# A change to a kernel

A Trainium2 kernel in raw Bass. Each change is traced through the code before it is run; then its result is given, and at the end why.

## The inputs

From the reference program:

~~~python
kernel_name = 'mk_macaron_d1_jaxref_r4_7a5e9a'
_drawn_inputs = setup_inputs
def setup_inputs(seed: int=0):
    np.random.seed(seed)
    _w = jnp.asarray
    def _L0_attn_setup():
        import jax, jax.numpy as jnp
        import numpy as np
        DIM = 256
        NUM_HEADS = 16
        DIM_HEAD = DIM // NUM_HEADS
        def _softmax(logits, axis=-1):
            logits = logits - jnp.max(logits, axis=axis, keepdims=True)
            e = jnp.exp(logits)
            return e / jnp.sum(e, axis=axis, keepdims=True)
        key = jax.random.key(seed)
        kx, kq, kk, kv, ko = jax.random.split(key, 5)
        s = 1.0 / np.sqrt(DIM)
        return {'x': jax.random.normal(kx, (4, 512, DIM), dtype=jnp.float32), 'Wq': jax.random.uniform(kq, (DIM, DIM), jnp.float32, -s, s), 'Wk': jax.random.uniform(kk, (DIM, DIM), jnp.float32, -s, s), 'Wv': jax.random.uniform(kv, (DIM, DIM), jnp.float32, -s, s), 'Wo': jax.random.uniform(ko, (DIM, DIM), jnp.float32, -s, s)}
    _L0_attn_in = _L0_attn_setup()
    def _L0_ffn_setup():
        import jax, jax.numpy as jnp
        import numpy as np
        BLOCK = 16
        _GRID = jnp.array([0.0, 0.5, 1.0, 1.5, 2.0, 3.0, 4.0, 6.0], dtype=jnp.float32)
        _MID = jnp.array([0.25, 0.75, 1.25, 1.75, 2.5, 3.5, 5.0], dtype=jnp.float32)
        def fp4_quant_dequant(x):
            shape = x.shape
            xb = x.reshape(shape[:-1] + (shape[-1] // BLOCK, BLOCK))
            scale = jnp.max(jnp.abs(xb), axis=-1, keepdims=True) / 6.0
            scale = jnp.maximum(scale, jnp.float32(1e-12))
            xn = xb / scale
            idx = jnp.searchsorted(_MID, jnp.abs(xn))
            q = _GRID[idx] * jnp.sign(xn) * scale
            return q.reshape(shape)
        def fp4_linear(x, w):
            xq = fp4_quant_dequant(x)
            wq = fp4_quant_dequant(w)
            return jnp.einsum('bsk,nk->bsn', xq, wq)
        key = jax.random.key(seed)
        k1, k2, k3, k4 = jax.random.split(key, 4)
        H, I = (256, 704)
        x = jax.random.normal(k1, (4, 1024, H), dtype=jnp.float32)
        w_gate = jax.random.normal(k2, (I, H), dtype=jnp.float32) * 0.02
        w_up = jax.random.normal(k3, (I, H), dtype=jnp.float32) * 0.02
        w_down = jax.random.normal(k4, (H, I), dtype=jnp.float32) * 0.02
        return {'x': x, 'w_gate': w_gate, 'w_up': w_up, 'w_down': w_down}
    _L0_ffn_in = _L0_ffn_setup()
    _d = {'L0_attn_x': _L0_attn_in['x'], 'L0_attn_Wq': _L0_attn_in['Wq'], 'L0_attn_Wk': _L0_attn_in['Wk'], 'L0_attn_Wv': _L0_attn_in['Wv'], 'L0_attn_Wo': _L0_attn_in['Wo'], 'L0_ffn_w_gate': _L0_ffn_in['w_gate'], 'L0_ffn_w_up': _L0_ffn_in['w_up'], 'L0_ffn_w_down': _L0_ffn_in['w_down']}
    _x0 = _d['L0_attn_x']
    _d['L0_attn_x'] = jax.random.normal(jax.random.fold_in(jax.random.key(seed), 1), (8, 1024, 256), dtype=_x0.dtype)
    del _x0
    return _d
def setup_inputs(seed=0):
    import zlib
    import numpy as np
    out = dict(_drawn_inputs(seed))
    spreads = {}
    factors = {'L0_attn_Wq': 5.036, 'L0_attn_Wk': 4.892}
    for name, (base, spread) in spreads.items():
        noise = np.random.default_rng([zlib.crc32(name.encode()), seed]).standard_normal(out[name].shape)
        drawn = base * np.exp(spread * noise) if base else spread * noise
        out[name] = jnp.asarray(drawn.astype(out[name].dtype))
    for name, factor in factors.items():
        out[name] = (out[name] * factor).astype(out[name].dtype)
    return out
~~~

## The kernel

This version passes the check below. Parts that the changes do not touch are left out, as marked.

~~~python
import numpy as np
import concourse.bass as bass
from concourse import mybir
from contextlib import ExitStack
F32 = mybir.dt.float32
BF16 = mybir.dt.bfloat16
F32R = mybir.dt.float32r
U32 = mybir.dt.uint32
ALU = mybir.AluOpType
ACT = mybir.ActivationFunctionType
AX = mybir.AxisListType
P = 128
BATCH, SEQ, DIM = 8, 1024, 256
HIDDEN = 704
HEADS, DH = 16, 16
ROWS = BATCH * SEQ
TILES = ROWS // P
SEQ_TILES = SEQ // P
KD = DIM // P
KH = -(-HIDDEN // P)
LAST_H = HIDDEN - (KH - 1) * P
# ... lines 22 to 24 left out
CHUNK = 512
# ... lines 26 to 32 left out
GROUP = 4
GROUPS = HEADS // GROUP
# ... lines 35 to 48 left out
def build(nc, x_in, wq_in, wk_in, wv_in, wo_in, wg_in, wu_in, wd_in, y_out):
    V, S, G, T = nc.vector, nc.scalar, nc.gpsimd, nc.tensor
    top = ExitStack()
    with top:
        def sem(name):
            return top.enter_context(nc.semaphore(name))
        def sb(ctx, name, shape, dt):
            return ctx.enter_context(nc.sbuf_tensor(name, shape, dt))
        gu_ps = top.enter_context(nc.psum_tensor("gu_ps", [P, 3, CHUNK], F32))
        xd_ps = top.enter_context(nc.psum_tensor("xd_ps", [P, CHUNK], F32))
        hT_ps = top.enter_context(nc.psum_tensor("hT_ps", [P, 2, CHUNK], F32))
        av_ps = top.enter_context(nc.psum_tensor("av_ps", [P, 2, CHUNK], F32))
        bank = [gu_ps[:, 0, :], gu_ps[:, 1, :], gu_ps[:, 2, :], xd_ps[:, :]]
        wide = [hT_ps[:, :, :], av_ps[:, :, :]]
        xs = sb(top, "xs", [P, TILES, DIM], F32)
        def split_weight(ctx, name, shape):
            return [sb(ctx, f"{name}_{part}", shape, F32R) for part in ("hi", "lo")]
        wguT = split_weight(top, "wguT", [P, KD, 2 * HIDDEN])
        wdT = split_weight(top, "wdT", [P, KH - 1, DIM])
        assert 2 * LAST_H == P
        wdT_last, wdT_last_hi = (sb(top, n, [P, DIM], F32R) for n in ("wdT_last", "wdT_last_hi"))
        woT = split_weight(top, "woT", [P, KD, DIM])
        ident = sb(top, "ident", [P, P], F32)
        neg_ident = sb(top, "neg_ident", [P, P], F32R)
        ident_bf = sb(top, "ident_bf", [P, P], BF16)
        mask_qk = sb(top, "mask_qk", [P, CHUNK], F32)
        mask_kq = sb(top, "mask_kq", [P, P], BF16)
        minus_half = sb(top, "minus_half", [P, 4], F32)
        eps_tile = sb(top, "eps_tile", [P, 4], F32)
        def group_buffers(ctx, r):
# ... lines 79 to 84 stand in the diff
        v_ones = nc.dram_tensor("v_ones", [TILES, P, HEADS, VCOLS], F32, kind="Internal").ap()
        max_rows = nc.dram_tensor("max_rows", [BATCH * GROUPS, 2, GROUP * SEQ], BF16, kind="Internal").ap()
        attn_cols = nc.dram_tensor("attn_cols", [DIM, ROWS], F32, kind="Internal").ap()
        o_all = nc.dram_tensor("o_all", [BATCH * GROUPS, 2, P, CHUNK], F32, kind="Internal").ap()
        o_rows, inverse_all = (nc.dram_tensor(n, [BATCH * GROUPS, 2 * GROUP, DH, CHUNK], F32, kind="Internal").ap()
                               for n in ("o_rows", "inverse_all"))
        sum_rows = nc.dram_tensor("sum_rows", [BATCH * GROUPS, 2, GROUP, CHUNK], F32, kind="Internal").ap()
        inverse_rows = nc.dram_tensor("inverse_rows", [BATCH * GROUPS, 2 * GROUP, CHUNK], F32, kind="Internal").ap()
        x_view = x_in.rearrange("b (t p) d -> p (b t) d", p=P)
        y_view = y_out.rearrange("b (t p) d -> p (b t) d", p=P)
        x_loaded = [sem(f"x_loaded{i}") for i in range(BATCH)]
        with ExitStack() as ctx:
            raw = [sb(ctx, "raw_gate", [P, KH, DIM], F32), sb(ctx, "raw_up", [P, KH, DIM], F32),
                   sb(ctx, "raw_down", [P, KD, KH * P], F32)]
            raw_qkvo = sb(ctx, "raw_qkvo", [P, 4, KD, DIM], F32)
            WN = KH * DIM
            amax, neg_scale, dscale, rec = (sb(ctx, f"w_{n}", [P, 3, WN // BLK], F32)
                                            for n in ("amax", "neg_scale", "dscale", "rec"))
            vv = sb(ctx, "w_v", [P, 3, WN], F32)
            mm = sb(ctx, "w_magic", [P, WN], F32)
            uu = sb(ctx, "w_u", [P, WN], F32)
# ... lines 106 to 118 left out
            for w in range(2):
                for k in range(KD):
                    for n in range(KH):
                        rows = P if n < KH - 1 else LAST_H
# ... lines 123 to 136 left out
            with nc.Block() as block:
                @block.sync
                def _(sp):
# ... lines 140 to 151 left out
                    for b in range(BATCH):
                        t = slice(b * SEQ_TILES, (b + 1) * SEQ_TILES)
                        sp.dma_start(xs[:, t, :], x_view[:, t, :]).then_inc(x_loaded[b], 16)
                @block.gpsimd
                def _(pool):
# ... lines 157 to 164 left out
                    G.affine_select(out=mask_qk[:], in_=mask_qk[:], compare_op=ALU.is_ge, fill=MASKED, base=CHUNK - P,
                                    pattern=[[-1, CHUNK]], channel_multiplier=1).then_inc(consts, 1)
# ... lines 167 to 187 left out
                def _(dve):
# ... lines 189 to 208 left out
                    def fp4(w):
# ... lines 210 to 217 left out
                        V.tensor_tensor(u, m, v, ALU.add).then_inc(w_step, 1)
                        dve.wait_ge(w_step, steps + 3)
                        V.tensor_tensor(v, m, u, ALU.subtract).then_inc(w_fp4, 1)
# ... lines 221 to 229 left out
                def _(pe):
# ... lines 231 to 243 left out
                    def less_high(q):
                        pe.wait_ge(w_hi, q + 1)
                        for slot, (_, _, dst, cols, rows, _) in enumerate(fours[q]):
                            last = T.matmul(place(q, slot, cols, rows), neg_ident[0:cols, 0:cols], dst[0], start=False,
# ... lines 248 to 256 left out
                def _(act):
                    def copy(q, part, ready, copied):
                        act.wait_ge(ready, q + 1)
                        for slot, (_, _, dst, cols, rows, low) in enumerate(fours[q]):
                            last = S.copy(dst[part], place(q, slot, cols, rows)[low if part else slice(0, cols), :])
                        last.then_inc(copied, 1)
                    for q in range(len(fours)):
                        copy(q, 0, w_tp, w_hi)
                        if q:
                            copy(q - 1, 1, w_rest, w_lo)
                    copy(len(fours) - 1, 1, w_rest, w_lo)
                    act.wait_ge(w_lo, len(fours))
# ... lines 269 to 360 stand in the diff
        ffn_sem = {n: sem(f"ffn_{n}") for n in names}
        def feed_forward(phase, store, begin=None, end=None):
            base = phase * TILES
            s = ffn_sem
            AHEAD, BEHIND = 6, 3
            BOTH = ("dscale", "nscale", "rec")
            with ExitStack() as ctx:
                begin = begin(ctx) if begin else {}
                end = end or {}
                def tmp(name, shape, dt=F32):
                    return sb(ctx, f"ffn{phase}_{name}", shape, dt)
# ... lines 372 to 375 left out
                u_z, g_z, xq = (tmp(n, [P, DIM]) for n in ("u_z", "g_z", "xq"))
                z, v_z = (tmp(n, [P, 2, DIM]) for n in ("z", "v_z"))
# ... lines 378 to 382 left out
                xT = [tmp(f"xT_{part}", [P, 2, KD * P], F32R) for part in ("hi", "lo")]
                hT = [tmp(f"hT_{part}", [P, KH * P], F32R) for part in ("hi", "lo")]
                gu_flat = gu_ps[:, :, :].rearrange("p a c -> p (a c)")
                gate_ps, up_ps = gu_flat[:, 0:HIDDEN], gu_flat[:, HIDDEN:2 * HIDDEN]
                av_flat = av_ps[:, :, :].rearrange("p a c -> p (a c)")
                av_h, av_z = av_flat[:, 0:HIDDEN], av_flat[:, HIDDEN:HIDDEN + DIM]
                hT_flat = hT_ps[:, :, :].rearrange("p a c -> p (a c)")[:, 0:KH * P]
                xT_ps, down_ps = xd_ps[:, 0:DIM], xd_ps[:, DIM:2 * DIM]
                GU_BANKS = [slice(a, min(a + CHUNK, 2 * HIDDEN)) for a in range(0, 2 * HIDDEN, CHUNK)]
                def x_tile(i):
                    return flat(xs[:, bass.ds(i, 1), :])
                def ok(i):
                    return not isinstance(i, int) or 0 <= i < TILES
                def done(eng, name, i):
                    before = (base + 1) if name not in BOTH else phase * (TILES + 4) + 5
                    if isinstance(i, int):
                        i = min(i, TILES - 1)
                        if i + before <= 0:
                            return
                    eng.wait_ge(s[name], i + before)
# ... lines 403 to 409 stand in the diff
                        step(i, i % 2)
                    if each:
                        each(None)
                    with eng.Fori(0, (last - first) // unroll) as it:
                        for n in range(unroll):
                            step(it * unroll + (first + n), n % 2)
                    for i in range(last, TILES + BEHIND):
                        step(i, i % 2)
                        if name in end and i in (TILES - 2, TILES):
                            if name == "tensor" and i == TILES:
                                done(eng, "h", TILES - 1)
                            c = -2 if i < TILES else -1
                            end[name](eng, c, c % 2, c // 2)
                with nc.Block() as block:
                    @block.vector
                    def _(dve):
                        def step(i, par):
                            if ok(i - 3):
                                done(dve, "hT_hi", i - 3)
                                done(dve, "down", i - 4)
                                V.tensor_tensor(hT[1][:], hT_flat, hT[0][:].bitcast(F32),
                                                ALU.subtract).then_inc(s["hT_lo"], 1)
# ... lines 432 to 449 left out
                            if ok(i + 3):
                                done(dve, "av_h", i - 1)
                                done(dve, "av_z", i + 3)
                                V.scalar_tensor_tensor(out=u_z[:], in0=av_z, scalar=MAGIC_FLOOR, in1=v_z[:, 1 - par, :],
                                                       op0=ALU.max, op1=ALU.add).then_inc(s["u_z"], 1)
                            if ok(i - 1):
                                done(dve, "av_h", i - 1)
                                done(dve, "av_z", i + 3)
                                V.scalar_tensor_tensor(out=u_h[:], in0=av_h, scalar=MAGIC_FLOOR, in1=v_h[:, 1 - par, :],
                                                       op0=ALU.max, op1=ALU.add).then_inc(s["u_h"], 1)
                            if ok(i - 3):
                                done(dve, "down", i - 3)
                                V.scalar_tensor_tensor(out=x_tile(i - 3), in0=down_ps, scalar=0.5,
                                                       in1=x_tile(i - 3), op0=ALU.mult,
                                                       op1=ALU.add).then_inc(s["resid"], 1)
# ... lines 465 to 470 left out
                            if ok(i - 1):
                                done(dve, "u_h", i - 1)
                                done(dve, "hq", i - 2)
                                V.scalar_tensor_tensor(out=g_h[:], in0=av_h, scalar=MAGIC_FLOOR, in1=u_h[:],
                                                       op0=ALU.max, op1=ALU.subtract).then_inc(s["g_h"], 1)
                            if ok(i + 3):
                                done(dve, "u_z", i + 3)
                                done(dve, "xq", i + 2)
                                V.scalar_tensor_tensor(out=g_z[:], in0=av_z, scalar=MAGIC_FLOOR, in1=u_z[:],
                                                       op0=ALU.max, op1=ALU.subtract).then_inc(s["g_z"], 1)
# ... lines 481 to 483 left out
                            if ok(i + 2):
                                done(dve, "xT_hi", i + 2)
                                V.tensor_tensor(xT[1][:, par, :], xT_ps, xT[0][:, par, :].bitcast(F32),
                                                ALU.subtract).then_inc(s["xT_lo"], 1)
                            if ok(i + 6):
                                V.bn_aggr(aggr[:], stats[:]).then_inc(s["aggr"], 1)
                        def other_batches(i):
# ... lines 491 to 493 left out
                            elif (i + AHEAD) % SEQ_TILES == 0:
                                dve.wait_ge(x_loaded[(i + AHEAD) // SEQ_TILES], 16)
                        steps("vector", dve, step, other_batches if phase == 0 else None)
                    @block.gpsimd
                    def _(pool):
                        def step(i, par):
# ... lines 500 to 512 left out
                            if ok(i + 5):
                                done(pool, "aggr", i + 5)
                                done(pool, "z", i + 4)
                                G.tensor_tensor(eps_var[:], aggr[:, 1:2], eps_tile[:, 0:1],
                                                ALU.add).then_inc(s["eps"], 1)
# ... lines 518 to 551 left out
                    def _(act):
                        def step(i, par):
                            if ok(i):
                                done(act, "h", i - 1)
                                done(act, "gate", i)
                                S.activation(silu[:], gate_ps, ACT.Silu).then_inc(s["silu"], 1)
                            if ok(i - 1):
                                done(act, "g_h", i - 2)
                                done(act, "g_z", i + 2)
                                done(act, "v_h", i - 1)
                                S.activation(av_h.bitcast(F32R), v_h[:, 1 - par, :], ACT.Abs,
                                             scale=MAGIC_SCALE).then_inc(s["av_h"], 1)
                            if ok(i + 3):
                                done(act, "g_h", i - 2)
                                done(act, "g_z", i + 2)
                                done(act, "v_z", i + 3)
                                S.activation(av_z.bitcast(F32R), v_z[:, 1 - par, :], ACT.Abs,
                                             scale=MAGIC_SCALE).then_inc(s["av_z"], 1)
                            if ok(i + 5):
                                done(act, "v_z", i + 3)
                                done(act, "shift", i + 5)
                                S.activation(z[:, 1 - par, :], x_tile(i + 5), ACT.Identity, bias=shift[:],
                                             scale=rstd[:]).then_inc(s["z"], 1)
                            if ok(i + 2):
                                done(act, "up", i)
                                done(act, "xT", i + 2)
                                S.copy(xT[0][:, par, :], xT_ps).then_inc(s["xT_hi"], 1)
                            if ok(i - 2):
                                done(act, "down", i - 3)
                                done(act, "hT_lo", i - 3)
                                done(act, "hT", i - 2)
                                S.copy(hT[0][:], hT_flat).then_inc(s["hT_hi"], 1)
                        steps("scalar", act, step)
                    @block.tensor
                    def _(pe):
# ... lines 587 to 593 left out
                        def step(i, par):
                            if ok(i):
                                done(pe, "xT_lo", i)
                                done(pe, "silu", i - 1)
                                up_project(0, par)
                            if ok(i + 1):
                                done(pe, "resid", i - 4)
                                done(pe, "xT_lo", i)
                                done(pe, "xq", i + 1)
                                for k in range(KD):
                                    last = T.transpose(xT_ps[:, k * P:(k + 1) * P], xq[:, k * P:(k + 1) * P],
                                                       ident[:])
                                last.then_inc(s["xT"], 1)
                            if ok(i):
                                done(pe, "h", i - 1)
                                up_project(1, par).then_inc(s["gate"], 1)
                                up_project(2, par).then_inc(s["up"], 1)
                            if ok(i - 3):
                                done(pe, "resid", i - 4)
                                done(pe, "xT_hi", i + 1)
                                done(pe, "xT_lo", i + 1)
                                done(pe, "hT_lo", i - 3)
                                for k in range(KH - 1):
                                    for n, (x, w) in enumerate(passes(hT, wdT)):
                                        T.matmul(down_ps, x[:, k * P:(k + 1) * P], w[:, k, :],
                                                 start=k == 0 and n == 0, stop=False)
                                T.matmul(down_ps, hT[0][:, (KH - 1) * P:KH * P], wdT_last[:, :], start=False, stop=False)
                                T.matmul(down_ps, hT[1][:, (KH - 1) * P:KH * P], wdT_last_hi[:, :], start=False,
                                         stop=True).then_inc(s["down"], 1)
                            if ok(i - 2):
                                done(pe, "hT_lo", i - 3)
                                done(pe, "hq", i - 2)
                                for k in range(KH):
                                    last = T.matmul(hT_flat[:, k * P:(k + 1) * P], hq[:, k * P:(k + 1) * P], ident[:],
                                                    is_transpose=True, start=k % 4 == 0, stop=True, skip_group_check=True)
                                last.then_inc(s["hT"], 1)
                        steps("tensor", pe, step)
# ... lines 631 to 639 stand in the diff
                                             xs[:, bass.ds(it * 2, 2), :]).then_inc(s["stored"], 16)
                            sp.wait_ge(s["stored"], 16 * (TILES // 2))
        att_sem = {n: sem(f"att_{n}") for n in
                   ("cleared smax masked reduced mx mT m_hi m_lo m_stored scoresA scoresB probsA probsB diag taken causal pv "
                    "o_sb o_sent sums o_packed inverse inverse_sent inverse_spread o_loaded ao filled").split()}
        stack_loaded = [sem(f"stack_loaded{r}") for r in range(RING)]
        max_loaded = [sem(f"max_loaded{r}") for r in range(RING)]
        ao_stored = sem("ao_stored")
        LOADS = 6 + 6 + 1
        def fill(sp, b, g):
            r = g % RING
            qs, ks, vs = ring[r]
            cols = bass.ds(b * SEQ, SEQ)
# ... lines 653 to 655 left out
            for part, times in ((0, 3), (1, 2), (2, 1)):
                for n in range(times):
                    sp.dma_start(qs[at:at + DH, :, :], q[part]).then_inc(stack_loaded[r], 16)
                    sp.dma_start(ks[at:at + DH, :, :], k[n]).then_inc(stack_loaded[r], 16)
                    at += DH
            sp.dma_start(vs[:, :, :, :].rearrange("p t h d -> p t (h d)"),
                         v_ones[bass.ds(b * SEQ_TILES, SEQ_TILES), :, g * GROUP:(g + 1) * GROUP, :]
# ... lines 663 to 667 left out
        CT = CHUNK // P
        CHUNKS = ROWS // CHUNK
# ... lines 670 to 678 left out
        def qkv_done(eng, name, c):
            if isinstance(c, int) and c < 0:
                return
            eng.wait_ge(qkv_sem[name], c + 1)
        def qkv_part_done(eng, name, c, j, per):
            if isinstance(c, int) and c < 0:
                return
            eng.wait_ge(qkv_sem[name], c * per + (j + 1))
# ... lines 687 to 690 left out
        def qkv_vector(dve, c, par, turn):
            s = qkv_sem
            parts, rest = (out_buffers.get(n) for n in ("parts", "rest"))
            def rests(js):
                for j in js:
                    qkv_part_done(dve, "lo", c - 2, j, 4)
                    qkv_part_done(dve, "hi", c, j, 4)
                    V.tensor_tensor(rest[:, par, j, :], qk_ps[j][:, :], parts[:, par, j, 0, :],
                                    ALU.subtract).then_inc(s["rest"], 1)
# ... lines 700 to 728 left out
        def qkv_gpsimd(pool, c, par, turn):
            s = qkv_sem
            parts, rest = (out_buffers.get(n) for n in ("parts", "rest"))
            if has_chunk(c + 2):
                qkv_done(pool, "aggr", c + 2)
                G.tensor_tensor(eps_var[:], aggr[:, :, 1:2].rearrange("p t o -> p (t o)"),
                                eps_tile[:, :], ALU.add).then_inc(s["eps"], 1)
# ... lines 736 to 739 left out
            if has_chunk(c):
                for j in range(4):
                    qkv_part_done(pool, "mid", c, j, 4)
                    G.tensor_tensor(parts[:, par, j, 2, :], rest[:, par, j, :], parts[:, par, j, 1, :],
                                    ALU.subtract).then_inc(s["lo"], 1)
# ... lines 745 to 779 left out
        def qkv_scalar(act, c, par, turn):
            s = qkv_sem
            parts, rest, vst = (out_buffers.get(n) for n in ("parts", "rest", "vst"))
            def highs(js):
                for j in js:
                    qkv_part_done(act, "qk", c, j, 4)
                    S.copy(parts[:, par, j, 0, :], qk_ps[j][:, :]).then_inc(s["hi"], 1)
            if has_chunk(c):
                if not (isinstance(c, int) and c < 2):
                    act.wait_ge(parts_out[par], turn * 64)
                    act.wait_ge(v_out[par], turn * 16)
# ... lines 791 to 796 left out
            if has_chunk(c):
                for j in range(2):
                    qkv_part_done(act, "rest", c, j, 4)
                    S.copy(parts[:, par, j, 1, :], rest[:, par, j, :]).then_inc(s["mid"], 1)
                highs((2, 3))
                for j in range(2, 4):
                    qkv_part_done(act, "rest", c, j, 4)
                    S.copy(parts[:, par, j, 1, :], rest[:, par, j, :]).then_inc(s["mid"], 1)
# ... lines 805 to 809 left out
        def qkv_stored(eng):
            for par in range(2):
                eng.wait_ge(v_out[par], 16 * (CHUNKS // 2))
                eng.wait_ge(parts_out[par], 64 * (CHUNKS // 2))
        qkv_steps = {"vector": qkv_vector, "gpsimd": qkv_gpsimd, "tensor": qkv_tensor, "scalar": qkv_scalar}
        def project_qkv():
            s = qkv_sem
            with ExitStack() as ctx:
# ... lines 818 to 821 left out
                def chunks(eng, step, halfway=None):
                    pairs = CHUNKS // 2 - 2
                    for c in range(2):
                        step(c, c % 2, c // 2)
                    for first, end in ((0, pairs // 2), (pairs // 2, pairs)):
                        if first and halfway:
                            halfway()
                        with eng.Fori(first, end) as it:
                            for par in range(2):
                                step(it * 2 + (2 + par), par, it + 1)
                    for c in range(CHUNKS - 2, CHUNKS):
                        step(c, c % 2, c // 2)
                with nc.Block() as block:
# ... lines 835 to 849 left out
                    def _(sp):
                        def step(c, par, turn):
                            if not has_chunk(c):
                                return
                            for j in range(4):
                                qkv_part_done(sp, "lo", c, j, 4)
                                m = (j % 2) * P
                                sp.dma_start(qk_parts[j // 2][:, m:m + P, bass.ds(c * CHUNK, CHUNK)]
                                             .rearrange("a p c -> p a c"), parts[:, par, j, :, :]
                                             ).then_inc(parts_out[par], 16)
                            qkv_done(sp, "v_sb", c * 2 + 1)
                            sp.dma_start(v_ones[bass.ds(c * CT, CT), :, :, :].rearrange("t p h d -> p t (h d)"),
                                         vst[:, par, :, :, :].rearrange("p t h d -> p t (h d)")
                                         ).then_inc(v_out[par], 16)
                        def fill_first():
                            for par in range(2):
                                sp.wait_ge(v_out[par], 16 * ((CHUNKS // 2 - 2) // 2))
                                sp.wait_ge(parts_out[par], 64 * ((CHUNKS // 2 - 2) // 2))
                            fill(sp, 0, 0)
                        chunks(sp, step, fill_first)
        def attention():
            s = att_sem
            NG = BATCH * GROUPS
            STEPS = [[(0, 0)], [(0, 3), (0, 1)], [(0, 2)], [(1, 0)], [(1, 4)], [(1, 1)], [(1, 7), (1, 5)], [(1, 2)],
                     [(1, 6)], [(1, 3)]]
            NS = len(STEPS)
# ... lines 876 to 925 left out
            o_group = sb(top, "o_group", [P, CHUNK], F32)
            o_inverse = sb(top, "o_inverse", [P, CHUNK], F32)
            LAST = (BATCH - 1, GROUPS - 1)
            def before(b, g):
                if g:
                    return b, g - 1
                return (b - 1, GROUPS - 1) if b else None
            def once(eng, name, n, k):
                value = n + k
                if isinstance(value, int) and value <= 0:
                    return
                eng.wait_ge(s[name], value)
            def load_sums(sp, b, g):
                n = b * GROUPS + g
                sp.wait_ge(s["o_sent"], min(64 * (n + 1) + 32, 64 * BATCH * GROUPS))
                once(sp, "inverse", n, 0)
                sp.dma_start(sums[:, :], sum_rows[n, :, :, :].rearrange("j h (q c) -> (j h q) c", c=PER_ROW)
# ... lines 943 to 961 stand in the diff
            def send_out(sp, b, g):
                n = b * GROUPS + g
                once(sp, "ao", n, 1)
                for j in range(2):
                    at = b * SEQ + j * CHUNK
                    sp.dma_start(attn_cols[g * GROUP * DH:(g + 1) * GROUP * DH, at:at + CHUNK],
                                 o_group[j * GROUP * DH:(j + 1) * GROUP * DH, :]).then_inc(ao_stored, 16)
            def divide(pool, b, g):
                n = b * GROUPS + g
                pool.wait_ge(s["o_loaded"], 32 * (n + 1))
                G.tensor_tensor(o_group[:, :], o_group[:, :], o_inverse[:, :], ALU.mult).then_inc(s["ao"], 1)
            def one_over(dve, b, g):
                n = b * GROUPS + g
# ... lines 975 to 978 left out
            with ExitStack() as ctx:
                part_max = sb(ctx, "part_max", [P, GROUP, SEQ_TILES, 2], F32)
                row_max = sb(ctx, "row_max", [P, GROUP * SEQ_TILES], F32)
                mT = sb(ctx, "mT", [GROUP * SEQ_TILES, 2, P], BF16)
# ... lines 983 to 999 left out
                with nc.Block() as block:
                    @block.sync
                    def _(sp):
                        def send_half(b, g, j):
                            n = b * GROUPS + g
                            once(sp, "o_sb", n * 2 + j, 1)
# ... lines 1006 to 1010 left out
                        def group(b, g, last):
                            n = b * GROUPS + g
                            prev, nxt = before(b, g), later(b, g, 3, last)
                            if prev:
                                send_half(*prev, 1)
                            if nxt:
                                once(sp, "pv", n * NS, 0)
                                fill(sp, *nxt)
                            if prev and before(*prev):
                                send_out(sp, *before(*prev))
                            send_half(b, g, 0)
# ... lines 1022 to 1029 stand in the diff
                        eng.wait_ge(stack_loaded[g % RING], b * (16 * LOADS) + 16 * LOADS)
                    @block.tensor
                    def _(pe):
                        def bank_free(b, g, e):
                            e -= BANKS
                            while True:
                                if e < 0:
                                    prev = before(b, g)
                                    if prev is None:
                                        once(pe, "reduced", 0, NU + EARLY)
                                        once(pe, "m_lo", 0, 1)
                                        return
                                    (b, g), e = prev, e + NE
                                last = isinstance(b, int) and b == BATCH - 1
                                kind, *which = ENTRIES[e]
                                n = b * GROUPS + g
                                if kind == "unit" and later(b, g, which[0], last):
                                    once(pe, "reduced", (n + which[0]) * NU, which[1] + 1)
                                    return
                                if kind == "turn_max" and later(b, g, 1, last):
                                    once(pe, "m_lo", n + 1, 1)
# ... lines 1051 to 1061 left out
                        def turn_max(b, g, ps):
                            once(pe, "mx", b * GROUPS + g, 1)
                            T.transpose(ps[0:GROUP * SEQ_TILES, 0:P], row_max[:], ident[:]).then_inc(s["mT"], 1)
# ... lines 1065 to 1081 left out
                        def values(b, g, i):
# ... lines 1083 to 1097 left out
                            mm.then_inc(s["pv"], 1)
# ... lines 1099 to 1113 left out
                        def group(b, g, last):
                            prev = before(b, g)
# ... lines 1116 to 1138 left out
                    def _(act):
                        act.wait_ge(s["cleared"], 2)
                        def m_hi(b, g, ps):
# ... lines 1142 to 1145 left out
                            S.copy(mT[:, 0, :], ps[0:GROUP * SEQ_TILES, 0:P]).then_inc(s["m_hi"], 1)
# ... lines 1147 to 1156 left out
                        def copy_out(b, g, j):
# ... lines 1158 to 1161 left out
                            S.copy(o_sb[:, :], o_ps[:, :]).then_inc(s["o_sb"], 1)
# ... lines 1163 to 1165 left out
                        def group(b, g, last):
                            n = b * GROUPS + g
                            prev, nxt = before(b, g), later(b, g, 1, last)
# ... lines 1169 to 1198 left out
                    def _(pool):
                        for r in range(RING):
                            if r == 2:
                                qkv_stored(pool)
                            G.memset(ring[r][1][STACK:STACK_MAX, :, :], -1.0).then_inc(s["filled"], 1)
# ... lines 1204 to 1221 left out
                    def _(dve):
# ... lines 1223 to 1225 left out
                        def reduce_unit(b, g, u, ps):
# ... lines 1227 to 1231 left out
                            if per == GROUP:
                                out = ps[:, :].rearrange("p (h w) -> p h w", h=per)
                                V.tensor_tensor(out, out, mask_qk[:, CHUNK - w:CHUNK].unsqueeze(1)
                                                .broadcast_to([P, per, w]), ALU.add).then_inc(s["masked"], 1)
# ... lines 1236 to 1255 left out
                        def m_lo(b, g, ps):
                            n = b * GROUPS + g
                            once(dve, "m_hi", n, 1)
                            V.tensor_tensor(mT[:, 1, :], ps[0:GROUP * SEQ_TILES, 0:P], mT[:, 0, :],
                                            ALU.subtract).then_inc(s["m_lo"], 1)
# ... lines 1261 to 1267 left out
                        def group(b, g, last):
                            prev, nxt = before(b, g), later(b, g, 1, last)
                            for i in range(NS):
# ... lines 1271 to 1273 left out
                                    finish_max(*nxt)
                                for of, u, ps in units[:1]:
                                    reduce_unit(*of, u, ps)
                                if i == MAX_STEP + 1 and nxt:
                                    m_lo(*nxt, max_bank)
                                for of, u, ps in units[1:]:
                                    reduce_unit(*of, u, ps)
# ... lines 1281 to 1288 stand in the diff
        until_qkv.close()
        last_group = attention()
        feed_forward(1, store=True, begin=lambda ctx: output_projection(ctx, last_group))
_INS = ["L0_attn_x", "L0_attn_Wq", "L0_attn_Wk", "L0_attn_Wv", "L0_attn_Wo", "L0_ffn_w_gate", "L0_ffn_w_up",
        "L0_ffn_w_down"]
def kernel(**inputs):
    import numpy as _np
# ... lines 1296 to 1309 left out
~~~

## The check

Each version is built for the chip and then run in the instruction-level simulator with its race detector on. The run must end, and the outputs must be finite and agree with the reference within bounds. A version can fail by a data race, a semaphore race, a deadlock, NaN or inf, wrong values, a read of memory that it has not written, or a refusal by the build. The simulator fills memory that was never written with NaN and refuses most reads of bytes that still belong to an earlier tile. The race detector takes semaphore waits and drains, with what follows from them, as order. Queue order serves between TensorE's matmuls and transposes, except in the row-tile case below; on another engine it does not order a compute instruction's write after an earlier compute instruction's read, whatever the distance. It also counts as data races, when nothing orders them, two engines on one PSUM bank and 32-partition quadrant, reads included; two matmuls from different row tiles of one tiling mode into one bank and quadrant; and two Pool instructions in which different Q7 cores both read or both write the same 16 partitions, the cores being counted from each operand's start partition. A wait on an engine's compute instruction covers its earlier compute instructions. Most reads of SBUF or PSUM bytes last written under another tensor's name are refused, padding included.

## Change 1, to the kernel above

~~~diff
--- before.py
+++ after.py
@@ -79,6 +79,8 @@
             return (sb(ctx, f"q_stack{r}", [P, GROUP, SEQ], BF16), sb(ctx, f"k_stack{r}", [P, GROUP, SEQ], BF16),
                     sb(ctx, f"v_group{r}", [P, SEQ_TILES, GROUP, VCOLS], F32))
         ring = [group_buffers(top, 0)]
+        attn_in = [ring[0][r // 2][:, :, :].bitcast(F32).rearrange("p h t -> p (h t)")[:, r % 2 * KD * CHUNK:(r % 2 + 1) * KD * CHUNK]
+                   .rearrange("p (k c) -> p k c", k=KD) for r in range(4)]
         until_qkv = top.enter_context(ExitStack())
         wqkvT = split_weight(until_qkv, "wqkvT", [P, 3, KD, DIM])
         qk_parts = [nc.dram_tensor(f"{n}_parts", [3, DIM, ROWS], BF16, kind="Internal").ap() for n in "qk"]
@@ -269,92 +271,76 @@
                     S.copy(wdT_last_hi[0:LAST_H, :], wdT_last[0:LAST_H, :].bitcast(F32))
         out_sem = {n: sem(f"out_{n}") for n in "aT_hi aT_lo proj resid".split()}
         A_RING = 4
+        OUT_CHUNKS = ROWS // CHUNK
+        OUT_FIRST = 10
+        OUT_PARTS = OUT_CHUNKS - OUT_FIRST + 3
         a_loaded = [sem(f"a_loaded{i}") for i in range(A_RING)]
+        def out_done(eng, name, c):
+            if c >= 0:
+                eng.wait_ge(out_sem[name], c + 1)
+        def load_out(sp, c):
+            out_done(sp, "aT_lo", c - A_RING)
+            sp.dma_start(attn_in[c % A_RING], attn_cols[:, c * CHUNK:(c + 1) * CHUNK]
+                         .rearrange("(k p) c -> p k c", p=P)).then_inc(a_loaded[c % A_RING], 16)
         def output_projection(ctx, last_group):
             s = out_sem
             CT = CHUNK // P
-            CHUNKS = ROWS // CHUNK
-            attn_in = sb(ctx, "out_a", [P, A_RING, KD, CHUNK], F32)
             aT = [sb(ctx, f"out_aT_{part}", [P, 2, KD, CHUNK], F32R) for part in ("hi", "lo")]
-            proj_ps = (bank[0:2], bank[2:4])
-            def done(eng, name, c):
-                if isinstance(c, int) and c < 0:
-                    return
-                eng.wait_ge(s[name], c + 1)
-            def has(c):
-                return not isinstance(c, int) or 0 <= c < CHUNKS
-            def chunks(eng, step, part):
+            proj_ps = (gu_ps[:, 0:2, :], hT_ps[:, :, :])
+            load_sums, send_inverse, spread_inverse, load_group, load_inverse, send_out = last_group["sync"]
+            def chunks(part):
                 if part == 0:
-                    for c in range(-1, A_RING):
-                        step(c, c % A_RING, c // A_RING)
-                    with eng.Fori(1, CHUNKS // A_RING - 1) as turn:
-                        for n in range(A_RING):
-                            step(turn * A_RING + n, n, turn)
-                for c in ((), (CHUNKS - 4, CHUNKS - 3), (CHUNKS - 2, CHUNKS - 1))[part]:
-                    step(c, c % A_RING, c // A_RING)
-            load_sums, load_group, send_out = last_group["sync"]
-            def sync(sp, part):
-                def step(c, r, turn):
-                    if has(c):
-                        done(sp, "aT_lo", c - A_RING)
-                        sp.dma_start(attn_in[:, r, :, :], attn_cols[:, bass.ds(c * CHUNK, CHUNK)]
-                                     .rearrange("(k p) c -> p k c", p=P)).then_inc(a_loaded[r], 16)
-                    if isinstance(c, int) and c == A_RING - 1:
-                        load_group(sp)
-                if part == 0:
-                    load_sums(sp)
-                if part == 2:
-                    send_out(sp)
-                    sp.wait_ge(ao_stored, 32 * BATCH * GROUPS)
-                chunks(sp, step, part)
+                    return range(-1, OUT_FIRST)
+                return (OUT_FIRST - 1 + part,)
+            def sync(sp):
+                then = {A_RING: send_inverse, A_RING + 1: spread_inverse, A_RING + 2: load_group,
+                        A_RING + 3: load_inverse, A_RING + 5: send_out}
+                load_sums(sp)
+                for c in range(A_RING, OUT_CHUNKS):
+                    if c == SEQ // CHUNK * (BATCH - 1):
+                        sp.wait_ge(ao_stored, 32 * BATCH * GROUPS)
+                    load_out(sp, c)
+                    if c in then:
+                        then[c](sp)
             def tensor(pe, part):
-                def step(c, r, turn):
-                    if has(c):
-                        done(pe, "resid", c - 2)
-                        done(pe, "aT_lo", c)
+                for c in chunks(part):
+                    if 0 <= c < OUT_CHUNKS:
+                        out_done(pe, "resid", c - 2)
+                        out_done(pe, "aT_lo", c)
                         for t in range(CT):
                             for k in range(KD):
                                 for n, (x, w) in enumerate(passes(aT, woT)):
-                                    last = T.matmul(proj_ps[r % 2][t // 2][:, (t % 2) * DIM:(t % 2 + 1) * DIM],
-                                                    x[:, r % 2, k, t * P:(t + 1) * P], w[:, k, :],
+                                    last = T.matmul(proj_ps[c % 2][:, t // 2, (t % 2) * DIM:(t % 2 + 1) * DIM],
+                                                    x[:, c % 2, k, t * P:(t + 1) * P], w[:, k, :],
                                                     start=k == 0 and n == 0, stop=k == KD - 1 and n == 2)
                         last.then_inc(s["proj"], 1)
-                chunks(pe, step, part)
-                if part == 2:
-                    done(pe, "resid", CHUNKS - 1)
+                if part == OUT_PARTS - 3:
+                    out_done(pe, "resid", OUT_CHUNKS - 2)
+                if part == OUT_PARTS - 1:
+                    out_done(pe, "resid", OUT_CHUNKS - 1)
             def scalar(act, part):
-                def step(c, r, turn):
-                    if has(c + 1):
-                        buf = (r + 1) % 2
-                        nr, nturn = (r + 1) % A_RING, turn + (r + 1) // A_RING
-                        act.wait_ge(a_loaded[nr], nturn * 16 + 16)
-                        done(act, "proj", c - 1)
-                        for k in range(KD):
-                            last = S.copy(aT[0][:, buf, k, :], attn_in[:, nr, k, :])
-                        last.then_inc(s["aT_hi"], 1)
-                chunks(act, step, part)
+                for c in chunks(part):
+                    if c + 1 < OUT_CHUNKS:
+                        act.wait_ge(a_loaded[(c + 1) % A_RING], 16 * ((c + 1) // A_RING + 1))
+                        out_done(act, "proj", c - 1)
+                        S.copy(aT[0][:, (c + 1) % 2, :, :], attn_in[(c + 1) % A_RING]).then_inc(s["aT_hi"], 1)
             def gpsimd(pool, part):
                 if part == 0:
                     last_group["gpsimd"](pool)
             def vector(dve, part):
-                def step(c, r, turn):
-                    if has(c + 1):
-                        buf = (r + 1) % 2
-                        done(dve, "aT_hi", c + 1)
-                        for k in range(KD):
-                            last = V.tensor_tensor(aT[1][:, buf, k, :], attn_in[:, (r + 1) % A_RING, k, :],
-                                                   aT[0][:, buf, k, :].bitcast(F32), ALU.subtract)
-                        last.then_inc(s["aT_lo"], 1)
-                    if has(c):
-                        done(dve, "proj", c)
-                        for u in range(2):
-                            rows = xs[:, bass.ds(c * CT + 2 * u, 2), :].rearrange("p t c -> p (t c)")
-                            last = V.tensor_tensor(rows, proj_ps[r % 2][u][:, :], rows, ALU.add)
-                        last.then_inc(s["resid"], 1)
-                    if isinstance(c, int) and c == 0:
+                for c in chunks(part):
+                    if c + 1 < OUT_CHUNKS:
+                        out_done(dve, "aT_hi", c + 1)
+                        V.tensor_tensor(aT[1][:, (c + 1) % 2, :, :], attn_in[(c + 1) % A_RING],
+                                        aT[0][:, (c + 1) % 2, :, :].bitcast(F32), ALU.subtract).then_inc(s["aT_lo"], 1)
+                    if 0 <= c < OUT_CHUNKS:
+                        out_done(dve, "proj", c)
+                        rows = xs[:, c * CT:(c + 1) * CT, :].rearrange("p t c -> p (t c)")
+                        V.tensor_tensor(rows, proj_ps[c % 2].rearrange("p a c -> p (a c)"), rows,
+                                        ALU.add).then_inc(s["resid"], 1)
+                    if c == 1:
                         last_group["vector"](dve)
-                chunks(dve, step, part)
-                done(dve, "resid", CHUNKS - 5 + 2 * part)
+                out_done(dve, "resid", 2 if part < OUT_PARTS - 1 else OUT_CHUNKS - 1)
             return {"sync": sync, "tensor": tensor, "scalar": scalar, "vector": vector, "gpsimd": gpsimd}
         names = ("stats aggr eps rstd shift z amax_z amax_h dscale nscale rec v_h v_z av_h av_z u_h u_z g_h g_z hq xq "
                  "xT xT_hi xT_lo gate up silu h hT hT_hi hT_lo down resid stored").split()
@@ -403,7 +389,7 @@
                 def steps(name, eng, step, each=None):
                     first, last, unroll = 4, TILES - 6, 6
                     for i in range(-AHEAD, first):
-                        if name in begin and i + AHEAD < 3:
+                        if name in begin and i + AHEAD < OUT_PARTS:
                             begin[name](eng, i + AHEAD)
                         if each:
                             each(i)
@@ -631,9 +617,8 @@
                     if store:
                         @block.sync
                         def _(sp):
-                            for part in range(3):
-                                if "sync" in begin:
-                                    begin["sync"](sp, part)
+                            if "sync" in begin:
+                                begin["sync"](sp)
                             with sp.Fori(0, TILES // 2) as it:
                                 sp.wait_ge(s["resid"], it * 2 + (base + 2))
                                 sp.dma_start(y_view[:, bass.ds(it * 2, 2), :],
@@ -943,19 +928,25 @@
                              ).then_inc(s["sums"], 16)
                 sp.dma_start(o_rows[n, :, :, :], o_all[n, :, :, :].rearrange("j (h r) c -> (j h) r c", r=VPAD)
                              [:, 0:DH, :]).then_inc(s["o_packed"], 16)
-            def load_group(sp, b, g):
+            def send_inverse(sp, b, g):
                 n = b * GROUPS + g
                 once(sp, "inverse", n, 1)
                 sp.dma_start(inverse_rows[n, :, :].rearrange("a (q c) -> (a q) c", c=PER_ROW), inverse[:, :]
                              ).then_inc(s["inverse_sent"], 16)
+            def spread_inverse(sp, b, g):
+                n = b * GROUPS + g
                 sp.wait_ge(s["inverse_sent"], 16 * (n + 1))
                 sp.dma_start(inverse_all[n, :, :, :], inverse_rows[n, :, :].unsqueeze(1)
                              .broadcast_to([2 * GROUP, DH, CHUNK])).then_inc(s["inverse_spread"], 16)
+            def load_group(sp, b, g):
+                n = b * GROUPS + g
                 if n:
                     sp.wait_ge(ao_stored, 32 * n)
                 sp.wait_ge(s["o_packed"], 16 * (n + 1))
                 sp.dma_start(o_group[:, :], o_rows[n, :, :, :].rearrange("a d c -> (a d) c")
                              ).then_inc(s["o_loaded"], 16)
+            def load_inverse(sp, b, g):
+                n = b * GROUPS + g
                 sp.wait_ge(s["inverse_spread"], 16 * (n + 1))
                 sp.dma_start(o_inverse[:, :], inverse_all[n, :, :, :].rearrange("a d c -> (a d) c")
                              ).then_inc(s["o_loaded"], 16)
@@ -1022,8 +1013,14 @@
                             if prev:
                                 load_sums(sp, *prev)
                             if prev:
+                                send_inverse(sp, *prev)
+                                spread_inverse(sp, *prev)
                                 load_group(sp, *prev)
+                                load_inverse(sp, *prev)
                         groups(sp, group)
+                        once(sp, "pv", (NG - GROUPS + 1) * NS, 0)
+                        for c in range(A_RING):
+                            load_out(sp, c)
                         send_half(*LAST, 1)
                         send_out(sp, *before(*LAST))
                     def loaded(eng, b, g):
@@ -1281,8 +1278,8 @@
                                 if i == MAX_STEP + 2 and prev:
                                     one_over(dve, *prev)
                         groups(dve, group)
-            return {"sync": (lambda sp: load_sums(sp, *LAST), lambda sp: load_group(sp, *LAST),
-                             lambda sp: send_out(sp, *LAST)),
+            return {"sync": [lambda sp, step=step: step(sp, *LAST) for step in
+                             (load_sums, send_inverse, spread_inverse, load_group, load_inverse, send_out)],
                     "vector": lambda dve: one_over(dve, *LAST), "gpsimd": lambda pool: divide(pool, *LAST)}
         feed_forward(0, store=False, end=qkv_steps)
         project_qkv()
~~~

### Trace

1. Hunks, in order.
- `attn_in`: four F32 views over `q_stack0` and `k_stack0`.
- Output projection: `out_sem`, `a_loaded`, `aT`; `proj_ps` moves to `gu_ps[:, 0:2]` and `hT_ps`; chunk loops unroll into 9 parts; `load_out` moves out.
- `steps`: `begin` is called while `i + AHEAD < OUT_PARTS`.
- FFN sync block: `begin["sync"]` is called once.
- `load_group` splits into four functions on `inverse_sent`, `inverse_spread`, `o_loaded`.
- Attention SP tail: a wait on `pv`, then loads of chunks 0 to 3.
- The returned `sync` list becomes six callables.

2. View shapes. BF16 `[P, 4, 1024]` bitcast to F32 is `[P, 4, 512]`, flattened to 2048. The slice is `(r%2)*1024` to `+1024`, viewed as `[P, 2, 512]`. r = 0,1 take q and r = 2,3 take k. All four are disjoint, 4-byte aligned, and inside `top`. The DMA from `attn_cols` `(k p) c -> p k c` fills all 128 partitions and 1024 elements, under the same tensor names as the later reads. No NaN or stale-name read arises.

3. Is ring 0 free when the attention tail loads it? `fill` uses `r = g % RING`, and `loaded` waits for `b*(16*LOADS)+16*LOADS`, one fill per batch per slot, so RING is 4. Slot 0's last user is (7,0), n = 28. The fill of n+3 waits for `pv` at n*NS, so NS increments make one group. The new wait is (32-4+1)*NS = 29*NS: groups 0 to 28 are finished, and PE's earlier score matmuls are covered. The fills and max rows were waited on by PE before those reads. Closed.

4. Are columns of chunks 0 to 3 stored? The SP queue alone does not order a DMA's read after an earlier DMA's write. In group (7,3), `load_group(7,2)` waits for `ao_stored` 32*30 = 960. The `send_out` calls issued by then are n = 0 to 29, exactly 960. Batches 0 to 6 are therefore in DRAM, which covers chunks 0 to 13. Chunk 14 waits for 1024. Closed.

5. SP sequence of the last group: `load_sums`; c=4 `send_inverse`; 5 `spread_inverse`; 6 `load_group`; 7 `load_inverse`; 9 `send_out`; 14 the wait for 1024. `send_inverse` needs `inverse` 32, made by DVE at c==1. Before it DVE needs `aT_hi` 3, from loads 0 to 2 that are already issued, and `proj` 2. `load_out(4)` needs `aT_lo` 1, `load_out(6)` needs 3 (made just before `one_over`), and `load_out(7)` needs 4. `load_group` waits for `ao_stored` 992, supplied by `send_out(before(LAST))`. Pool's `divide` waits for `o_loaded` 1024, which `load_group` and `load_inverse` supply at c=6 and 7. No cycle appears here.

6. Ring reuse. `load_out(c)` waits for `aT_lo` c-3, so DVE's read is done, and ACT's too because DVE waited for `aT_hi`. `a_loaded[r]` receives its second 16 only after the first was consumed, and ACT waits for `16*((c+1)//4+1)`: chunk 0 gives 16, chunk 10 gives 48, chunk 15 gives 64. One load is in flight per semaphore, as the Trainium skill's DMA page asks. The `aT` rewrite for chunk c+1 waits for `proj` c, the last reader of that half.

7. Parts. OUT_PARTS = 9. Part 0 covers c = -1 to 9; part p covers c = 9+p, so part 6 is c = 15 and parts 7 and 8 are empty. `steps` calls parts 0 to 8 at i = -6 to 2, below `first = 4`. DVE reads tile p after part p and waits for `resid` 3, meaning tiles 0 to 11; part 8 waits for 16. All tile reads are covered.

8. PSUM. Even c uses `gu` banks 0 and 1, odd c the two `hT` banks. FFN writes `gu` first at i=0, part 6, where PE has waited for `resid` 15 (chunk 14 read). FFN transposes into `hT` first at i=2, part 8, after `resid` 16. `xd` at i=-1 and `av` at i=-3 are no longer shared with the projection. Each matmul writes 256 columns inside one bank. Two groups per bank run one after another, so a second `start` clears bits only after the first group is complete. DVE reads one PSUM operand and one SBUF operand.

9. Does the interleaving deadlock? DVE step -2 (part 4) waits for `xT_hi` of tile 0, hence PE step -1, after PE part 5. PE part 5 needs `resid` 13 (DVE part 3) and `aT_lo` 15 (DVE part 4, before its step). Good. DVE step -1 waits for PE step 0, after PE part 6, which needs `aT_lo` 16 and `resid` 15, both from DVE part 5. DVE step 0 waits for PE step 1, where part 7 is empty. PE part 8 needs `resid` 16 from DVE part 6. ACT part p waits for `proj` of chunk 8+p from PE part p-1. No cycle.

10. A lost order: formerly every `attn_in` load followed `load_sums`, whose `o_sent` wait of 2048 covers the last `send_half`. Now chunks 0 to 3 load before `send_half(*LAST, 1)`, so ACT may write `aT` while that DMA still reads `o_sb`. The last attention wait reaches only `o_sent` 2016 through `load_sums(7,2)`. If `o_sb` belongs to the attention context and shares bytes with `aT` (16 KiB), this is a race. The allocation of `o_sb` is left out, and so is any later wait, so it cannot be decided. The other FFN buffers are safer: DVE's steps follow `one_over`, which needs the sums.

11. Pool's operands are unchanged. Space shrinks by the 16 KiB `out_a`. The store loop starts after all loads are issued and waits for FFN `resid`.

12. Weighing: semaphores, banks, slots and DRAM order all close. The riskiest new access is the chunk 0 to 3 load into `q_stack0`/`k_stack0`, closed by `once(sp, "pv", (NG - GROUPS + 1) * NS, 0)`. What remains is the possible `o_sb`/`aT` overlap, a data race if present. The forecast is a pass, with B as the alternative.

Verdict before the run: it passes the check (chance of passing: 68 in 100).

### Result

The version passed the check. It also gave the right result on a Trainium2 chip.

## Why change 1 passed

A near version failed with a data race:

~~~text
PsumBankConflict: PSUM bank conflict (core 0): DVE READ(gu_ps) and the earlier PE WRITE(gu_ps) both use PSUM bank 1, partitions 0-31, and nothing orders them: the earlier instruction is PE instruction #9176 and engine DVE is only synchronized with PE instructions through #9170.
Prior Instruction I-23703 :  PE Matmult out=[dt.float32@gu_ps_set+512:[[1536, 128], [1, 512]]] in=[dt.float32r@wguT_hi_set+1920:[[2816, 128], [1, 512]], dt.float32r@ffn1_xT_lo_set+128:[[512, 128], [1, 128]]] start_tensor_calc=False stop_tensor_calc=True tile_size=(128, 128) tile_position=(0, 0)  update:S[ffn_gate]++1
[cut]
~~~

From that version to this one:

~~~diff
--- before.py
+++ after.py
@@ -315,6 +315,8 @@
                                                     start=k == 0 and n == 0, stop=k == KD - 1 and n == 2)
                         last.then_inc(s["proj"], 1)
-                if part >= OUT_PARTS - 2:
-                    out_done(pe, "resid", OUT_CHUNKS - OUT_PARTS + part)
+                if part == OUT_PARTS - 3:
+                    out_done(pe, "resid", OUT_CHUNKS - 2)
+                if part == OUT_PARTS - 1:
+                    out_done(pe, "resid", OUT_CHUNKS - 1)
             def scalar(act, part):
                 for c in chunks(part):
@@ -328,13 +330,13 @@
             def vector(dve, part):
                 for c in chunks(part):
-                    if 0 < c <= OUT_CHUNKS:
-                        out_done(dve, "proj", c - 1)
-                        rows = xs[:, (c - 1) * CT:c * CT, :].rearrange("p t c -> p (t c)")
-                        V.tensor_tensor(rows, proj_ps[(c - 1) % 2].rearrange("p a c -> p (a c)"), rows,
-                                        ALU.add).then_inc(s["resid"], 1)
                     if c + 1 < OUT_CHUNKS:
                         out_done(dve, "aT_hi", c + 1)
                         V.tensor_tensor(aT[1][:, (c + 1) % 2, :, :], attn_in[(c + 1) % A_RING],
                                         aT[0][:, (c + 1) % 2, :, :].bitcast(F32), ALU.subtract).then_inc(s["aT_lo"], 1)
+                    if 0 <= c < OUT_CHUNKS:
+                        out_done(dve, "proj", c)
+                        rows = xs[:, c * CT:(c + 1) * CT, :].rearrange("p t c -> p (t c)")
+                        V.tensor_tensor(rows, proj_ps[c % 2].rearrange("p a c -> p (a c)"), rows,
+                                        ALU.add).then_inc(s["resid"], 1)
                     if c == 1:
                         last_group["vector"](dve)
~~~

The easiest break is PSUM reuse where the unrolled projection overlaps the feed-forward. Chunk 14 is even, so its result lies in `gu_ps[:, 0:2, :]`, and the feed-forward's first `up_project` calls at i=0, after part 6, write the same banks. In part 6 (c=15) the ordinary PE waits reach only `resid` 14 and `aT_lo` 16. DVE raises `aT_lo` to 16 before its chunk 14 addition, so neither covers that read. What covers it is `if part == OUT_PARTS - 3: out_done(pe, "resid", OUT_CHUNKS - 2)`, which waits for `resid` 15 in part 6.

The near version waited for 15 only from `part >= OUT_PARTS - 2`, part 7, and DVE read chunk 14 one part later. Its message names DVE's read of `gu_ps` against the matmul updating `ffn_gate`, in bank 1.

The DVE reorder is needed too. With the old order, `resid` 15 would come in DVE part 6, after DVE step -1, which needs PE step 0, after PE part 6: a cycle (not run). Now DVE part 5 supplies it.

The deciding rule, in the check and the Trainium skill's PSUM page, is that two engines on one bank and quadrant must be ordered.

The trace in hindsight. The forecast was right. Step 8 decided it, with `resid` 15 waited for in part 6 before the first `gu` write; step 9 showed that DVE part 5 supplies it without a cycle. One clause is false and changes nothing: step 8 says that `av` is "no longer shared with the projection", but the old `proj_ps` used only `bank`, that is the `gu_ps` banks and `xd_ps`, so `av_ps` was never shared with it. The other steps hold. The recount agrees: 9 parts, 29*NS, `ao_stored` 960, 992 and 1024, `o_sent` 2016, `a_loaded` 48 for chunk 10 and 64 for chunk 15. Step 10 rested on the left-out allocation of `o_sb` and left a possible race open. The pass settles that the detector found no such race. Step 8 did not say that the chunk's other waits would have missed the read.

To carry over. When a projection loop is unrolled across the start of the next phase and shares PSUM banks with it, find the last read of each bank and check that the writing engine waits for that count, or for something that covers it, before its first new write. Then check that the reader can reach that count without needing the writer's next step.
